# A change to a kernel

A Trainium2 kernel in raw Bass. Each change is traced through the code before it is run; then its result is given, and at the end why.

## The inputs

From the reference program:

~~~python
kernel_name = 'mk_adj_preln_d2_adj_512_12f1bc'
~~~

The reference program's inputs, by name, type and shape:

~~~text
x: float32 [64, 256, 512]
adj: float32 [256, 256]
L0_gnn_Wq: float32 [512, 512]
L0_gnn_bq: float32 [512]
L0_gnn_Wk: float32 [512, 512]
L0_gnn_bk: float32 [512]
L0_gnn_Wv: float32 [512, 512]
L0_gnn_bv: float32 [512]
L1_gnn_Wq: float32 [512, 512]
L1_gnn_Wk: float32 [512, 512]
L1_gnn_Wv: float32 [512, 512]
~~~

## The kernel

This version passes the check below.

~~~python
import concourse.bass as bass
from concourse import mybir
from contextlib import ExitStack
def adjacency_attention_two_layers(
    nc: bass.Bass,
    x: bass.AP,
    adj: bass.AP,
    wq0: bass.AP,
    bq0: bass.AP,
    wk0: bass.AP,
    bk0: bass.AP,
    wv0: bass.AP,
    bv0: bass.AP,
    wq1: bass.AP,
    wk1: bass.AP,
    wv1: bass.AP,
    out: bass.AP,
):
    fp32 = mybir.dt.float32
    fp16 = mybir.dt.float16
    ALU = mybir.AluOpType
    ACT = mybir.ActivationFunctionType
    GRAPHS, N, D = x.shape
    HEADS, HD = 8, 64
    P = 128
    PAIRS = GRAPHS // 2
    TOK = 2 * N
    TILES = TOK // P
    NT = N // P
    KT = D // P
    UNITS = 2 * HEADS
    EPS = 1e-5
    WS = 32.0
    QS = -WS * HD ** -0.5
    SCORE = -1.0 / (QS * WS * HD ** 0.5)
    MASK = 1.0e9 / SCORE
    SPLIT = ((0, 0), (0, 1), (1, 0))
    BIG = 3.0e38
    RING = 4
    SLOTS = [("q", 0, 0), ("rel", 1, 2), ("k", 0, 0), ("v", 0, 0), ("v", 1, 0), ("out", 0, 2), ("v", 2, 0),
             ("v", 3, 0), ("out", 1, 2), ("q", 1, 0), ("out", 2, 2), ("k", 1, 0), ("out", 3, 2), ("q", 2, 0),
             ("k", 2, 0), ("rv", 0, 1), ("rv", 1, 1), ("q", 3, 0), ("rv", 2, 1), ("rv", 3, 1), ("rq", 0, 1),
             ("rq", 1, 1), ("rq", 2, 1), ("rq", 3, 1), ("k", 3, 0), ("rel", 0, 1)]
    PERIOD = len(SLOTS)
    SCORED = [5, 13, 19, 26]
    MASKED = [5, 8, 13, 16, 19, 22, 26, 28]
    MULTIPLIED = [9, 10, 12, 13, 17, 18, 20, 21, 23, 24, 26, 27, 29, 30, 31, 32]
    BESIDE = {1: [("squares", 0, 2), ("rel_scale", 0, 2)],
              2: [("residual", 2, 1), ("rel_split", 0, 2)],
              4: [("squares", 1, 2), ("rel_scale", 1, 2)],
              5: [("rel_split", 1, 2)],
              8: [("residual", 3, 1)],
              9: [("ln1_stats", 0, 1), ("ln1_stats", 1, 1)],
              10: [("ln1_stats", 2, 1), ("ln1_stats", 3, 1), ("ln1_power", 0, 1)],
              12: [("ln1_scale", 0, 1), ("ln1_apply", 0, 1), ("ln1_split", 0, 1), ("ln1_apply", 1, 1),
                   ("ln1_split", 1, 1), ("ln1_apply", 2, 1), ("ln1_split", 2, 1), ("ln1_apply", 3, 1),
                   ("ln1_split", 3, 1), ("ln0_stats", 0, -1), ("ln0_stats", 1, -1)],
              13: [("ln0_stats", 2, -1), ("ln0_stats", 3, -1), ("ln0_power", 0, -1)],
              16: [("ln0_scale", 0, -1)],
              17: [("residual", 0, 0)],
              18: [("ln0_apply", 0, -1), ("ln0_split", 0, -1), ("ln0_apply", 1, -1), ("ln0_split", 1, -1)],
              21: [("ln0_apply", 2, -1), ("ln0_split", 2, -1)],
              23: [("residual", 1, 0)],
              24: [("ln0_apply", 3, -1), ("ln0_split", 3, -1)]}
    LOADS = {13: [("x_res", 0, 0), ("x_res", 1, 0)], 14: [("x_res", 2, 0), ("x_res", 3, 0)],
             1: [("x_in", 0, -1), ("x_in", 1, -1)], 2: [("x_in", 2, -1), ("x_in", 3, -1)]}
    def on(at, steps):
        return [(kind, n, slot // PERIOD) for slot, kind, n in steps if slot % PERIOD == at]
    FIRST = [(slot, 2 * j) for j, slot in enumerate(MASKED)]
    SECOND = [(slot + 1, 2 * j + 1) for j, slot in enumerate(MASKED)]
    BY_UNIT = sorted(FIRST + SECOND)
    ENDED = [slot + 1 for slot in MASKED[1::2]]
    def tensor_slot(at):
        return (on(at, [(slot, "scores", m) for m, slot in enumerate(SCORED)]) + [SLOTS[at]]
                + on(at, [(slot, "pv", n) for n, slot in enumerate(MULTIPLIED)]))
    def other_slot(at):
        steps = on(at, [(slot + 1, "norm", m) for m, slot in enumerate(MULTIPLIED[3::4])])
        kind, n, back = SLOTS[at - 1]
        before = [(kind, n, back + (at == 0))]
        if kind == "v":
            steps += before
        steps += on(at, [(slot, "mask", n) for slot, n in FIRST])
        if kind != "v":
            steps += before
        steps += on(at, [(slot - 1, "mask", n) for slot, n in SECOND])
        steps += on(at, [(slot + 1, "inverse", m) for m, slot in enumerate(ENDED)])
        steps += BESIDE.get(at, [])
        for slot, n in BY_UNIT:
            steps += on(at, [(slot, "exp", n), (slot, "split", n)])
        return steps + LOADS.get(at, [])
    TENSOR_PLAN = [step for at in range(PERIOD) for step in tensor_slot(at)]
    PLAN = [step for at in range(PERIOD) for step in other_slot(at)]
    TURNS = PAIRS + 2
    PROJECT = [(kind, n) for kind, n, _ in SLOTS if kind in ("q", "k", "v")]
    RELATE = [(kind, n) for back in (1, 2) for kind, n, b in SLOTS if b == back]
    HALVED = [st for st in RELATE if st[0] in ("rq", "rv")]
    NPC, NRC, NRH = len(PROJECT), len(RELATE), len(HALVED)
    REL_LAST = RELATE.index(("rel", 1)) + 1
    SETUP = [st for st in RELATE if st[0] in ("rq", "rv") or st == ("rel", 0)]
    NSETUP = len(SETUP)
    def pairs(plan):
        for turn in range(TURNS):
            for kind, n, back in plan:
                if kind in ("rv", "rq", "rel") and turn - back == -1 and (kind, n) in SETUP:
                    yield "setup_" + kind, n, turn - back
                elif 0 <= turn - back < PAIRS:
                    yield kind, n, turn - back
    KINDS = ("q", "k", "v", "rv", "rq", "rel", "out", "setup_rv", "setup_rq", "setup_rel")
    PRODUCTS = [step for step in pairs(TENSOR_PLAN) if step[0] in KINDS]
    BANKS = 3
    BANK = {step: i % BANKS for i, step in enumerate(PRODUCTS)}
    IN_BANK_BEFORE = dict(zip(PRODUCTS[BANKS:], PRODUCTS))
    def unit(u):
        return u // 4, (u % 4) // 2, u % 2
    xv = x.rearrange("(n g) (t p) d -> n p (g t) d", g=2, p=P)
    ov = out.rearrange("(n g) (t p) d -> n p (g t) d", g=2, p=P)
    ctx = ExitStack()
    with ctx:
        def sb(name, shape, dt=fp32):
            return ctx.enter_context(nc.sbuf_tensor(name, shape, dt))
        def bank(name, shape):
            return ctx.enter_context(nc.psum_tensor(name, shape, fp32))
        def sem(name):
            return ctx.enter_context(nc.semaphore(name))
        wq = sb("wq", [P, 2, KT, D], fp16)
        wk = sb("wk", [P, 2, KT, D], fp16)
        wv = sb("wv", [P, 2, KT, D], fp16)
        wm = sb("wm", [P, 2, KT, D], fp16)
        wvt = sb("wvt", [P, 2, KT, D], fp16)
        bq = sb("bq", [P, KT])
        bk = sb("bk", [P, KT])
        bv = sb("bv", [P, D])
        ident = sb("ident", [P, P])
        mask = sb("mask", [P, NT, N])
        adj_t = sb("adj_t", [P, NT, N])
        half = sb("half", [P, TILES])
        x_in = sb("x_in", [P, TILES, D])
        h = sb("h", [P, 2, D])
        h_halves = sb("h_halves", [P, TILES, 2, D], fp16)
        h0t = sb("h0t", [P, 2, 2, KT, TOK], fp16)
        q_st = sb("q_st", [P, KT, 2, TOK], fp16)
        k_st = sb("k_st", [P, KT, 2, TOK], fp16)
        v_sum = sb("v_sum", [P, 2, D])
        v = sb("v", [P, 2, 2, TILES, D], fp16)
        x_res = sb("x_res", [P, 2, TILES, D])
        masked = sb("masked", [P, 2, NT, N])
        neg_max = sb("neg_max", [P, 2, NT])
        probs = sb("probs", [P, 2, NT, N])
        halves = sb("halves", [P, RING, 2, NT * N], fp16)
        row_sum = sb("row_sum", [P, 2, TILES, 2])
        row_inv = sb("row_inv", [P, 2, TILES, 2])
        probs_t = sb("probs_t", [P, RING, 2, NT, NT, P], fp16)
        attn = sb("attn", [P, 2, TILES * 2, HD])
        h1t = sb("h1t", [P, 2, KT, TOK], fp16)
        rq = sb("rq", [P, 2, KT, TOK], fp16)
        rv = sb("rv", [P, 2, TILES, D], fp16)
        rel = sb("rel", [P, 2, NT, N])
        rel_halves = sb("rel_halves", [P, 2, 2, NT * N], fp16)
        rel_t = sb("rel_t", [P, 2, 2, NT, NT, P], fp16)
        sq_sum = sb("sq_sum", [P, 2, NT])
        sq_pow = sb("sq_pow", [P, 2, NT])
        sq_work = sb("sq_work", [P, NT])
        rel_inv = sb("rel_inv", [P, 2, NT])
        result = sb("result", [P, 2, D])
        adj_in = result[:, 0, :].rearrange("p (t n) -> p t n", t=NT)
        stats = sb("stats", [P, 2, TILES, 6])
        moments = sb("moments", [P, 2, TILES, 2])
        var = sb("var", [P, 2, TILES])
        guess = sb("guess", [P, 2, TILES])
        ln_work = sb("ln_work", [P, 2, TILES])
        rstd = sb("rstd", [P, 2, TILES])
        shift = sb("shift", [P, 2, TILES])
        S = [bank(f"S{i}", [P, NT, N]) for i in range(4)]
        O = bank("O", [P, TILES * 2, HD])
        B = [bank(f"B{i}", [P, TOK]) for i in range(BANKS)]
        x_loaded = [sem(f"x_loaded{t}") for t in range(TILES)]
        res_loaded = [sem(f"res_loaded{i}") for i in range(2)]
        w_loaded = [sem(f"w_loaded{i}") for i in range(6)]
        small_loaded = sem("small_loaded")
        adj_loaded = sem("adj_loaded")
        stored = [sem(f"stored{i}") for i in range(2)]
        consts_ready = sem("consts_ready")
        ident_zero = sem("ident_zero")
        w_high = sem("w_high")
        w_low = sem("w_low")
        scaled = sem("scaled")
        setup_product = sem("setup_product")
        setup_high = sem("setup_high")
        setup_done = sem("setup_done")
        p_product = sem("p_product")
        p_high = sem("p_high")
        p_done = sem("p_done")
        v_low = sem("v_low")
        scored = sem("scored")
        maxed = sem("maxed")
        exped = sem("exped")
        halved_high = sem("halved_high")
        halved_low = sem("halved_low")
        turned = [sem(f"turned{i}") for i in range(RING)]
        summed = sem("summed")
        inverted = sem("inverted")
        normed = sem("normed")
        residual = sem("residual")
        settled = sem("settled")
        r_product = sem("r_product")
        r_high = sem("r_high")
        r_done = sem("r_done")
        squared = sem("squared")
        rel_guess = sem("rel_guess")
        rel_steps = sem("rel_steps")
        rel_scale = sem("rel_scale")
        rel_high = sem("rel_high")
        rel_low = sem("rel_low")
        rel_turned = [sem(f"rel_turned{i}") for i in range(2)]
        ln_steps = [sem(f"ln_steps{i}") for i in range(2)]
        ln_var = [sem(f"ln_var{i}") for i in range(2)]
        ln_guess = [sem(f"ln_guess{i}") for i in range(2)]
        ln_scale = [sem(f"ln_scale{i}") for i in range(2)]
        ln_done = [sem(f"ln_done{i}") for i in range(2)]
        h_high = [sem(f"h_high{i}") for i in range(2)]
        h_low = [sem(f"h_low{i}") for i in range(2)]
        h_turned = [[sem(f"h_turned{i}_{t}") for t in range(TILES)] for i in range(2)]
        block = ctx.enter_context(nc.Block())
        def as_weight(buffer):
            return buffer[:, :, :, :].rearrange("p a k t -> p (a k t)").bitcast(fp32)\
                                     .rearrange("p (k t) -> p k t", k=KT)
        stage = [as_weight(rv), as_weight(rq), x_res[:, 1, :, :]]
        def need(eng, semaphore, value):
            if value > 0:
                eng.wait_ge(semaphore, value)
        @block.sync
        def _(sp):
            def turn_h(layer, n, pair):
                sp.wait_ge(h_low[layer], TILES * pair + n + 1)
                dst = h0t[:, pair % 2] if layer == 0 else h1t
                cols = dst[:, :, :, n * P:(n + 1) * P].rearrange("p a k t -> p (a k) t")
                sp.dma_start_transpose(cols, h_halves[:, n, :, :].rearrange("p a d -> p (a d)"))\
                    .then_inc(h_turned[layer][n], 16)
            for t in range(TILES):
                sp.dma_start(x_in[:, t, :], xv[0][:, t, :]).then_inc(x_loaded[t], 16)
            sp.dma_start(stage[0], wq0.rearrange("(t p) n -> p t n", p=P)).then_inc(w_loaded[0], 16)
            sp.dma_start(adj_in, adj.rearrange("(t p) n -> p t n", p=P)).then_inc(adj_loaded, 16)
            for n in range(TILES):
                turn_h(0, n, 0)
            for n, w in enumerate((wv1, wq1, wk1)):
                sp.wait_ge(w_low, n + 1)
                sp.dma_start(stage[n], w.rearrange("(t p) n -> p t n", p=P)).then_inc(w_loaded[3 + n], 16)
            for kind, n, p in pairs(PLAN):
                if kind == "x_in" and p > 0:
                    sp.wait_ge(ln_done[0], TILES * (p - 1) + n + 1)
                    sp.dma_start(x_in[:, n, :], xv[p][:, n, :]).then_inc(x_loaded[n], 16)
                elif kind == "x_res":
                    if p == 1 and n == 0:
                        sp.wait_ge(setup_done, NSETUP)
                    need(sp, r_done, NRC * (p - 2) + RELATE.index(("out", n)) + 1)
                    sp.dma_start(x_res[:, p % 2, n, :], xv[p][:, n, :]).then_inc(res_loaded[p % 2], 16)
                elif kind == "split":
                    sp.wait_ge(halved_low, UNITS * p + n + 1)
                    sp.dma_start_transpose(
                        probs_t[:, n % RING, :, :, :, :].rearrange("p h i j q -> p (h i j) q"),
                        halves[:, n % RING, :, :].rearrange("p h k -> p (h k)")).then_inc(turned[n % RING], 16)
                elif kind == "ln0_split" and p > 0:
                    need(sp, p_product, NPC * (p - 1))
                    turn_h(0, n, p)
                elif kind == "ln1_split":
                    if p > 0:
                        sp.wait_ge(r_product, NRC * (p - 1) + REL_LAST)
                    turn_h(1, n, p)
                elif kind == "rel_split":
                    sp.wait_ge(rel_low, 2 * p + n + 1)
                    need(sp, r_product, NRC * p)
                    sp.dma_start_transpose(
                        rel_t[:, n, :, :, :, :].rearrange("p h i j q -> p (h i j) q"),
                        rel_halves[:, n, :, :].rearrange("p h k -> p (h k)")).then_inc(rel_turned[n], 16)
                elif kind == "out":
                    sp.wait_ge(r_done, NRC * p + RELATE.index(("out", n)) + 1)
                    sp.dma_start(ov[p][:, n, :], result[:, n % 2, :]).then_inc(stored[n % 2], 16)
            for i in range(2):
                sp.wait_ge(stored[i], 16 * PAIRS * TILES // 2)
        @block.gpsimd
        def _(pool):
            nc.gpsimd.memset(ident[:, :], 0.0).then_inc(ident_zero, 1)
            nc.gpsimd.memset(half[:, :], -0.5).then_inc(consts_ready, 1)
            pool.wait_ge(ident_zero, 1)
            nc.gpsimd.affine_select(out=ident[:, :], in_=ident[:, :], compare_op=ALU.not_equal, fill=1.0,
                                    base=0, pattern=[[-1, P]], channel_multiplier=1).then_inc(consts_ready, 1)
            pool.wait_ge(consts_ready, 2)
            def ln_power(layer, count):
                pool.wait_ge(ln_var[layer], count)
                nc.gpsimd.tensor_tensor(guess[:, layer, :], var[:, layer, :], half[:, :],
                                        ALU.pow).then_inc(ln_guess[layer], 1)
            def h_low_half(layer, n, pair):
                pool.wait_ge(h_high[layer], TILES * pair + n + 1)
                nc.gpsimd.tensor_tensor(h_halves[:, n, 1, :], h[:, n % 2, :],
                                        h_halves[:, n, 0, :], ALU.subtract).then_inc(h_low[layer], 1)
            ln_power(0, 1)
            for n in range(TILES):
                h_low_half(0, n, 0)
            for kind, n, p in pairs(PLAN):
                if kind == "v":
                    pool.wait_ge(p_high, NPC * p + PROJECT.index((kind, n)) + 1)
                    nc.gpsimd.tensor_tensor(v[:, p % 2, 1, n, :], v_sum[:, n % 2, :], v[:, p % 2, 0, n, :],
                                            ALU.subtract).then_inc(v_low, 1)
                elif kind == "split":
                    pool.wait_ge(halved_high, UNITS * p + n + 1)
                    nc.gpsimd.tensor_tensor(halves[:, n % RING, 1, :],
                                            probs[:, n % 2, :, :].rearrange("p t n -> p (t n)"),
                                            halves[:, n % RING, 0, :], ALU.subtract).then_inc(halved_low, 1)
                elif kind == "ln0_power" and p > 0:
                    ln_power(0, p + 1)
                elif kind == "ln1_power":
                    ln_power(1, p + 1)
                elif kind == "ln0_split" and p > 0:
                    h_low_half(0, n, p)
                elif kind == "ln1_split":
                    h_low_half(1, n, p)
                elif kind == "residual":
                    if n == 0:
                        pool.wait_ge(res_loaded[p % 2], 16 * TILES * (p // 2 + 1))
                    pool.wait_ge(normed, KT * p + n + 1)
                    cols = x_res[:, p % 2, :, n * P:(n + 1) * P]
                    nc.gpsimd.tensor_tensor(cols, cols,
                                            attn[:, n % 2, :, :].rearrange("p (t e) d -> p t (e d)", e=2),
                                            ALU.add).then_inc(residual, 1)
                elif kind == "rel_scale":
                    pool.wait_ge(squared, 2 * p + n + 1)
                    nc.gpsimd.tensor_tensor(sq_pow[:, n, :], sq_sum[:, n, :], half[:, 0:NT],
                                            ALU.pow).then_inc(rel_guess, 1)
        @block.scalar
        def _(act):
            act.dma_start(bq[:, :], bq0.rearrange("(m p) -> p m", p=P),
                          allow_slow_non_contiguous=True).then_inc(small_loaded, 16)
            act.dma_start(bk[:, :], bk0.rearrange("(m p) -> p m", p=P),
                          allow_slow_non_contiguous=True).then_inc(small_loaded, 16)
            act.dma_start(bv[:, :], bv0.partition_broadcast(P)).then_inc(small_loaded, 16)
            def ln_apply(layer, src, n, pair, before, count):
                act.wait_ge(ln_scale[layer], pair + 1)
                if n >= 2:
                    act.wait_ge(h_low[layer], TILES * pair + n - 1)
                else:
                    need(act, before, count)
                nc.scalar.activation(h[:, n % 2, :], src[:, n, :], ACT.Relu, scale=rstd[:, layer, n:n + 1],
                                     bias=shift[:, layer, n:n + 1]).then_inc(ln_done[layer], 1)
            def h_high_half(layer, n, pair, before, count):
                act.wait_ge(ln_done[layer], TILES * pair + n + 1)
                need(act, before, count)
                nc.scalar.activation(h_halves[:, n, 0, :], h[:, n % 2, :],
                                     ACT.Copy).then_inc(h_high[layer], 1)
            def weight_high(n, w, scale):
                act.wait_ge(w_loaded[n], 16)
                nc.scalar.activation(w[:, 0, :, :], stage[n], ACT.Copy, scale=scale).then_inc(w_high, 1)
            for n in range(2):
                ln_apply(0, x_in, n, 0, h_low[0], 0)
            for n in range(2):
                h_high_half(0, n, 0, h_turned[0][n], 0)
            act.dma_start(stage[1], wk0.rearrange("(t p) n -> p t n", p=P)).then_inc(w_loaded[1], 16)
            weight_high(0, wq, QS)
            for n in range(2, 4):
                ln_apply(0, x_in, n, 0, h_low[0], 0)
            for n in range(2, 4):
                h_high_half(0, n, 0, h_turned[0][n], 0)
            act.dma_start(stage[2], wv0.rearrange("(t p) n -> p t n", p=P)).then_inc(w_loaded[2], 16)
            weight_high(1, wk, WS)
            weight_high(2, wv, WS)
            act.wait_ge(scaled, 1)
            def setup_high_half(step, bank_):
                kind, n = step
                c = SETUP.index(step)
                if kind != "rel":
                    act.wait_ge(setup_product, c + 1)
                    dst = (wm if kind == "rq" else wvt)[:, 0, n, :]
                    nc.scalar.activation(dst, bank_[:, :], ACT.Copy, scale=WS).then_inc(setup_high, 1)
            for kind, n, p in pairs(PLAN):
                if kind in ("q", "k"):
                    c = PROJECT.index((kind, n))
                    act.wait_ge(p_product, NPC * p + c + 1)
                    if p > 0:
                        act.wait_ge(scored, UNITS * (p - 1) + 4 * n + 4)
                    dst, b = (q_st, bq) if kind == "q" else (k_st, bk)
                    nc.scalar.activation(dst[:, n, 0, :], B[BANK[kind, n, p]][:, :], ACT.Identity,
                                         bias=b[:, n:n + 1]).then_inc(p_high, 1)
                elif kind == "v":
                    need(act, summed, UNITS * (p - 1))
                    act.wait_ge(p_done, NPC * p + PROJECT.index((kind, n)) + 1)
                    nc.scalar.activation(v[:, p % 2, 0, n, :], v_sum[:, n % 2, :], ACT.Copy).then_inc(p_high, 1)
                elif kind == "exp":
                    m, g, e = unit(n)
                    act.wait_ge(maxed, UNITS * p + n + 1)
                    need(act, halved_low, UNITS * p + n - 1)
                    if n % 4 == 0:
                        need(act, inverted, KT * p + m - 1)
                    for i in range(NT):
                        ins = nc.scalar.activation(probs[:, n % 2, i, :], masked[:, n % 2, i, :], ACT.Exp,
                                                   bias=neg_max[:, n % 2, i:i + 1], scale=-1.0,
                                                   accum_out=row_sum[:, m % 2, g * NT + i, e:e + 1])
                    ins.then_inc(exped, 1)
                elif kind == "split":
                    act.wait_ge(exped, UNITS * p + n + 1)
                    need(act, summed, UNITS * p + n - RING + 1)
                    nc.scalar.activation(halves[:, n % RING, 0, :],
                                         probs[:, n % 2, :, :].rearrange("p t n -> p (t n)"),
                                         ACT.Copy).then_inc(halved_high, 1)
                elif kind in ("setup_rq", "setup_rv", "setup_rel"):
                    setup_high_half((kind[6:], n), B[BANK[kind, n, p]])
                elif kind in ("rq", "rv"):
                    c = RELATE.index((kind, n))
                    act.wait_ge(r_product, NRC * p + c + 1)
                    dst = (rq if kind == "rq" else rv)[:, 0, n, :]
                    nc.scalar.activation(dst, B[BANK[kind, n, p]][:, :], ACT.Copy).then_inc(r_high, 1)
                elif kind == "squares":
                    act.wait_ge(r_done, NRC * p + RELATE.index(("rel", n)) + 1)
                    need(act, rel_turned[n], 16 * p)
                    dump = rel_halves[:, n, :, :].rearrange("p a k -> p (a k)").bitcast(fp32)
                    for i in range(NT):
                        ins = nc.scalar.activation(dump[:, i * N:(i + 1) * N], rel[:, n, i, :], ACT.Square,
                                                   accum_out=sq_sum[:, n, i:i + 1])
                    ins.then_inc(squared, 1)
                elif kind == "rel_split":
                    act.wait_ge(rel_scale, 2 * p + n + 1)
                    act.wait_ge(squared, 2 * p + n + 1)
                    for i in range(NT):
                        ins = nc.scalar.activation(rel_halves[:, n, 0, i * N:(i + 1) * N], rel[:, n, i, :],
                                                   ACT.Copy, scale=rel_inv[:, n, i:i + 1])
                    ins.then_inc(rel_high, 1)
                elif kind == "ln0_apply" and p > 0:
                    ln_apply(0, x_in, n, p, h_low[p > 1], TILES * max(p - 2, 0) + n + 3)
                elif kind == "ln0_split" and p > 0:
                    h_high_half(0, n, p, h_turned[p > 1][n], 16 * max(p - 1, 1))
                elif kind == "ln1_apply":
                    ln_apply(1, x_res[:, p % 2, :, :], n, p, h_low[0], TILES * min(p + 1, PAIRS - 1) + n + 3)
                elif kind == "ln1_split":
                    h_high_half(1, n, p, h_turned[0][n], 16 * min(p + 2, PAIRS))
        @block.vector
        def _(dve):
            def settle():
                dve.sem_inc(settled, 1)
            def refine(value, y, work, result_, done, steps, base):
                nc.vector.tensor_tensor(work, y, value, ALU.mult).then_inc(steps, 1)
                dve.wait_ge(steps, base + 1)
                nc.vector.tensor_tensor(work, work, y, ALU.mult).then_inc(steps, 1)
                dve.wait_ge(steps, base + 2)
                nc.vector.tensor_scalar(work, work, -0.5, 1.5, ALU.mult, ALU.add).then_inc(steps, 1)
                dve.wait_ge(steps, base + 3)
                nc.vector.tensor_tensor(result_, y, work, ALU.mult).then_inc(done, 1)
            LN_STEPS = 6
            def ln_stats(layer, src, t, count):
                base = LN_STEPS * (count - 1)
                ins = nc.vector.bn_stats(stats[:, layer, t, :], src[:, t, :])
                if t < TILES - 1:
                    return
                ins.then_inc(ln_steps[layer], 1)
                dve.wait_ge(ln_steps[layer], base + 1)
                settle()
                for t in range(TILES):
                    ins = nc.vector.bn_aggr(moments[:, layer, t, :], stats[:, layer, t, :])
                ins.then_inc(ln_steps[layer], 1)
                dve.wait_ge(ln_steps[layer], base + 2)
                nc.vector.tensor_scalar(var[:, layer, :], moments[:, layer, :, 1], EPS, None,
                                        ALU.add).then_inc(ln_var[layer], 1)
            def ln_scales(layer, count):
                base = LN_STEPS * (count - 1)
                dve.wait_ge(ln_guess[layer], count)
                refine(var[:, layer, :], guess[:, layer, :], ln_work[:, layer, :], rstd[:, layer, :],
                       ln_steps[layer], ln_steps[layer], base + 2)
                dve.wait_ge(ln_steps[layer], base + LN_STEPS)
                nc.vector.scalar_tensor_tensor(shift[:, layer, :], moments[:, layer, :, 0], -1.0,
                                               rstd[:, layer, :], ALU.mult, ALU.mult).then_inc(ln_scale[layer], 1)
            for t in range(TILES):
                dve.wait_ge(x_loaded[t], 16)
                ln_stats(0, x_in, t, 1)
            ln_scales(0, 1)
            for n, (w, scale) in enumerate(((wq, QS), (wk, WS), (wv, WS))):
                dve.wait_ge(w_high, n + 1)
                nc.vector.scalar_tensor_tensor(w[:, 1, :, :].rearrange("p t n -> p (t n)"),
                                               stage[n].rearrange("p t n -> p (t n)"), scale,
                                               w[:, 0, :, :].rearrange("p t n -> p (t n)"),
                                               ALU.mult, ALU.subtract).then_inc(w_low, 1)
            dve.wait_ge(small_loaded, 48)
            for b, scale in ((bq, QS), (bk, WS), (bv, WS)):
                ins = nc.vector.tensor_scalar(b[:, :], b[:, :], scale, None, ALU.mult)
            dve.wait_ge(adj_loaded, 16)
            nc.vector.tensor_scalar(mask[:, :, :], adj_in, 0.0, MASK,
                                    ALU.is_equal, ALU.mult).then_inc(scaled, 1)
            dve.wait_ge(scaled, 1)
            def setup_low_half(step, bank_):
                kind, n = step
                c = SETUP.index(step)
                if kind == "rel":
                    dve.wait_ge(setup_product, c + 1)
                    nc.vector.tensor_copy(adj_t[:, :, :].rearrange("p t n -> p (t n)"),
                                          bank_[:, :]).then_inc(setup_done, 1)
                else:
                    dve.wait_ge(setup_high, c + 1 - (c > SETUP.index(("rel", 0))))
                    w = wm if kind == "rq" else wvt
                    nc.vector.scalar_tensor_tensor(w[:, 1, n, :], bank_[:, :], WS, w[:, 0, n, :],
                                                   ALU.mult, ALU.subtract).then_inc(setup_done, 1)
            for kind, n, p in pairs(PLAN):
                if kind in ("q", "k"):
                    c = PROJECT.index((kind, n))
                    dve.wait_ge(p_high, NPC * p + c + 1)
                    dst, b = (q_st, bq) if kind == "q" else (k_st, bk)
                    nc.vector.scalar_tensor_tensor(dst[:, n, 1, :], B[BANK[kind, n, p]][:, :], b[:, n:n + 1],
                                                   dst[:, n, 0, :], ALU.add, ALU.subtract).then_inc(p_done, 1)
                elif kind == "v":
                    c = PROJECT.index((kind, n))
                    dve.wait_ge(p_product, NPC * p + c + 1)
                    need(dve, v_low, TILES * p + n - 1)
                    nc.vector.tensor_tensor(v_sum[:, n % 2, :], B[BANK[kind, n, p]][:, :], bv[:, :],
                                            ALU.add).then_inc(p_done, 1)
                elif kind == "mask":
                    dve.wait_ge(scored, UNITS * p + n - n % 2 + 2)
                    need(dve, exped, UNITS * p + n - 1)
                    settle()
                    for i in range(NT):
                        ins = nc.vector.tensor_tensor_reduce(
                            out=masked[:, n % 2, i, :], in0=S[n % 4][:, i, :], in1=mask[:, i, :],
                            scale=SCORE, scalar=BIG, op0=ALU.add, op1=ALU.min,
                            accum_out=neg_max[:, n % 2, i:i + 1])
                    ins.then_inc(maxed, 1)
                elif kind == "inverse":
                    dve.wait_ge(exped, UNITS * p + 4 * n + 4)
                    nc.vector.reciprocal(row_inv[:, n % 2, :, :], row_sum[:, n % 2, :, :]).then_inc(inverted, 1)
                elif kind == "norm":
                    dve.wait_ge(summed, UNITS * p + 4 * n + 4)
                    dve.wait_ge(inverted, KT * p + n + 1)
                    need(dve, residual, KT * p + n - 1)
                    inv = row_inv[:, n % 2, :, :].rearrange("p t e -> p (t e)")
                    nc.vector.scalar_tensor_tensor(attn[:, n % 2, :, :], O[:, :, :], 1.0 / WS,
                                                   inv.unsqueeze(2).broadcast_to([P, TILES * 2, HD]),
                                                   ALU.mult, ALU.mult).then_inc(normed, 1)
                elif kind in ("setup_rq", "setup_rv", "setup_rel"):
                    setup_low_half((kind[6:], n), B[BANK[kind, n, p]])
                elif kind in ("rq", "rv"):
                    c = RELATE.index((kind, n))
                    dve.wait_ge(r_high, NRH * p + HALVED.index((kind, n)) + 1)
                    dst = rq if kind == "rq" else rv
                    nc.vector.tensor_tensor(dst[:, 1, n, :], B[BANK[kind, n, p]][:, :], dst[:, 0, n, :],
                                            ALU.subtract).then_inc(r_done, 1)
                elif kind == "rel":
                    c = RELATE.index((kind, n))
                    dve.wait_ge(r_product, NRC * p + c + 1)
                    need(dve, rel_low, 2 * (p - 1) + n + 1)
                    nc.vector.tensor_tensor(rel[:, n, :, :], B[BANK[kind, n, p]][:, :].rearrange("p (t n) -> p t n", t=NT),
                                            adj_t[:, :, :], ALU.mult).then_inc(r_done, 1)
                elif kind == "rel_split":
                    dve.wait_ge(rel_high, 2 * p + n + 1)
                    for i in range(NT):
                        cols = slice(i * N, (i + 1) * N)
                        ins = nc.vector.scalar_tensor_tensor(rel_halves[:, n, 1, cols], rel[:, n, i, :],
                                                             rel_inv[:, n, i:i + 1], rel_halves[:, n, 0, cols],
                                                             ALU.mult, ALU.subtract)
                    ins.then_inc(rel_low, 1)
                elif kind == "out":
                    c = RELATE.index((kind, n))
                    dve.wait_ge(r_product, NRC * p + c + 1)
                    need(dve, stored[n % 2], 16 * (2 * p + n // 2))
                    nc.vector.scalar_tensor_tensor(result[:, n % 2, :], B[BANK[kind, n, p]][:, :], 1.0 / WS,
                                                   x_res[:, p % 2, n, :], ALU.mult, ALU.add).then_inc(r_done, 1)
                elif kind == "rel_scale":
                    dve.wait_ge(rel_guess, 2 * p + n + 1)
                    refine(sq_sum[:, n, :], sq_pow[:, n, :], sq_work[:, :], rel_inv[:, n, :], rel_scale,
                           rel_steps, 6 * p + 3 * n)
                elif kind == "ln0_stats" and p > 0:
                    dve.wait_ge(x_loaded[n], 16 * (p + 1))
                    ln_stats(0, x_in, n, p + 1)
                elif kind == "ln0_scale" and p > 0:
                    ln_scales(0, p + 1)
                elif kind == "ln1_stats":
                    if n == 0:
                        dve.wait_ge(residual, KT * (p + 1))
                    ln_stats(1, x_res[:, p % 2, :, :], n, p + 1)
                elif kind == "ln1_scale":
                    ln_scales(1, p + 1)
        @block.tensor
        def _(pe):
            def product(dst, left, right, pairs):
                for n, (i, j) in enumerate(pairs):
                    ins = nc.tensor.matmul(dst, left(i), right(j), start=(n == 0), stop=(n == len(pairs) - 1))
                return ins
            over_features = [((h1_, k), (h2_, k)) for k in range(KT) for h1_, h2_ in SPLIT]
            def col(n, size=P):
                return slice(n * size, (n + 1) * size)
            pe.wait_ge(consts_ready, 2)
            def free_bank(kind, n, p):
                before = IN_BANK_BEFORE.get((kind, n, p))
                if before is None:
                    return
                kind, n, p = before
                if kind in ("q", "k", "v"):
                    pe.wait_ge(p_done, NPC * p + PROJECT.index((kind, n)) + 1)
                elif p < 0:
                    pe.wait_ge(setup_done, SETUP.index((kind[6:], n)) + 1)
                else:
                    pe.wait_ge(r_done, NRC * p + RELATE.index((kind, n)) + 1)
            def setup_chunk(step, dst):
                kind, n = step
                if kind == "rq":
                    if n == 0:
                        pe.wait_ge(w_loaded[4], 16)
                        pe.wait_ge(w_loaded[5], 16)
                    for k in range(KT):
                        ins = nc.tensor.matmul(dst[:, :], stage[1][:, k, col(n)], stage[2][:, k, :],
                                               start=(k == 0), stop=(k == KT - 1))
                elif kind == "rv":
                    if n == 0:
                        pe.wait_ge(w_loaded[3], 16)
                    for k in range(KT):
                        ins = nc.tensor.transpose(dst[:, col(k)], stage[0][:, k, col(n)], ident[:, :])
                else:
                    pe.wait_ge(adj_loaded, 16)
                    for i in range(NT):
                        for j in range(NT):
                            ins = nc.tensor.transpose(dst[:, i * N + j * P:i * N + (j + 1) * P],
                                                      adj_in[:, j, col(i)], ident[:, :])
                ins.then_inc(setup_product, 1)
            for kind, n, p in pairs(TENSOR_PLAN):
                if kind in ("q", "k", "v"):
                    c = PROJECT.index((kind, n))
                    dst = B[BANK[kind, n, p]]
                    free_bank(kind, n, p)
                    if kind == "v":
                        if p == 0 and n == 0:
                            pe.wait_ge(w_low, 3)
                        ins = product(dst[:, :], lambda i: h0t[:, p % 2, i[0], i[1], col(n)],
                                      lambda j: wv[:, j[0], j[1], :], over_features)
                    else:
                        if p == 0 and n == 0:
                            pe.wait_ge(w_low, 1 if kind == "q" else 2)
                        if (kind, n) == PROJECT[0]:
                            for t in range(TILES):
                                pe.wait_ge(h_turned[0][t], 16 * (p + 1))
                        w = wq if kind == "q" else wk
                        ins = product(dst[:, :], lambda i: w[:, i[0], i[1], col(n)],
                                      lambda j: h0t[:, p % 2, j[0], j[1], :], over_features)
                    ins.then_inc(p_product, 1)
                elif kind == "scores":
                    pe.wait_ge(p_done, NPC * p + PROJECT.index(("k", n)) + 1)
                    need(pe, maxed, UNITS * p + 4 * n)
                    for g in range(2):
                        for i in range(NT):
                            for t, (hq, hk) in enumerate(SPLIT):
                                for e in range(2):
                                    own = col(e, HD)
                                    ins = nc.tensor.matmul(S[2 * g + e][:, i, :], q_st[own, n, hq, col(g * NT + i)],
                                                           k_st[own, n, hk, col(g, N)], start=(t == 0),
                                                           stop=(t == len(SPLIT) - 1))
                        ins.then_inc(scored, 2)
                elif kind == "pv":
                    m, g, e = unit(n)
                    if n in (0, 2):
                        pe.wait_ge(v_low, TILES * p + n + 2)
                    if n % 4 == 0:
                        need(pe, normed, KT * p + m)
                    pe.wait_ge(turned[n % RING], 16 * (p * UNITS // RING + n // RING + 1))
                    for i in range(NT):
                        ins = product(O[:, (g * NT + i) * 2 + e, :],
                                      lambda k: probs_t[:, n % RING, k[0], i, k[1], :],
                                      lambda k: v[:, p % 2, k[0], g * NT + k[1], col(2 * m + e, HD)],
                                      [((h1_, j), (h2_, j)) for j in range(NT) for h1_, h2_ in SPLIT])
                    ins.then_inc(summed, 1)
                elif kind in ("setup_rq", "setup_rv", "setup_rel"):
                    free_bank(kind, n, p)
                    setup_chunk((kind[6:], n), B[BANK[kind, n, p]])
                elif kind in ("rq", "rv", "rel", "out"):
                    c = RELATE.index((kind, n))
                    dst = B[BANK[kind, n, p]]
                    if p == 0 and c == 0:
                        pe.wait_ge(setup_done, NSETUP)
                    free_bank(kind, n, p)
                    if kind == "rq":
                        ins = product(dst[:, :], lambda i: wm[:, i[0], i[1], col(n)],
                                      lambda j: h1t[:, j[0], j[1], :], over_features)
                    elif kind == "rv":
                        pe.wait_ge(h_turned[1][n], 16 * (p + 1))
                        ins = product(dst[:, :], lambda i: h1t[:, i[0], i[1], col(n)],
                                      lambda j: wvt[:, j[0], j[1], :], over_features)
                    elif kind == "rel":
                        if n == 0:
                            pe.wait_ge(r_done, NRC * p + RELATE.index(("rq", KT - 1)) + 1)
                        for i in range(NT):
                            ins = product(dst[:, col(i, N)], lambda k: rq[:, k[0], k[1], col(n * NT + i)],
                                          lambda k: h1t[:, k[0], k[1], col(n, N)], over_features)
                    else:
                        g, i = n // NT, n % NT
                        if i == 0:
                            pe.wait_ge(rel_turned[g], 16 * (p + 1))
                            pe.wait_ge(r_done, NRC * p + RELATE.index(("rv", g * NT + NT - 1)) + 1)
                        ins = product(dst[:, :], lambda k: rel_t[:, g, k[0], i, k[1], :],
                                      lambda k: rv[:, k[0], g * NT + k[1], :],
                                      [((h1_, j), (h2_, j)) for j in range(NT) for h1_, h2_ in SPLIT])
                    ins.then_inc(r_product, 1)
_INS = ['x', 'adj', 'L0_gnn_Wq', 'L0_gnn_bq', 'L0_gnn_Wk', 'L0_gnn_bk', 'L0_gnn_Wv', 'L0_gnn_bv',
        'L1_gnn_Wq', 'L1_gnn_Wk', 'L1_gnn_Wv']
def kernel(**inputs):
    import numpy as _np
    import concourse.bacc as _bacc
    from concourse import mybir as _mybir
    from concourse.bass_utils import run_bass_kernel_spmd as _run
    nc = _bacc.Bacc("TRN2", target_bir_lowering=False, num_devices=1)
    arrays, args = {}, []
    for name in _INS:
        a = _np.ascontiguousarray(inputs[name])
        arrays[f"in_{name}_dram"] = a
        args.append(nc.dram_tensor(f"in_{name}_dram", a.shape, _mybir.dt.from_np(a.dtype), kind="ExternalInput").ap())
    shape = inputs['x'].shape
    args.append(nc.dram_tensor("out_0_dram", shape, _mybir.dt.float32, kind="ExternalOutput").ap())
    adjacency_attention_two_layers(nc, *args)
    r = _run(nc, [arrays], core_ids=[0])
    return r.results[0]["out_0_dram"]
~~~

## The check

Each version is built for the chip and then run in the instruction-level simulator with its race detector on. The run must end, and the outputs must be finite and agree with the reference within bounds. A version can fail by a data race, a semaphore race, a deadlock, NaN or inf, wrong values, a read of memory that it has not written, or a refusal by the build. The simulator fills memory that was never written with NaN and refuses most reads of bytes that still belong to an earlier tile.

## Change 1, to the kernel above

~~~diff
--- before.py
+++ after.py
@@ -37,14 +37,14 @@
     SPLIT = ((0, 0), (0, 1), (1, 0))
     BIG = 3.0e38
     RING = 4
-    SLOTS = [("q", 0, 0), ("rel", 1, 2), ("k", 0, 0), ("v", 0, 0), ("v", 1, 0), ("out", 0, 2), ("v", 2, 0),
+    SLOTS = [("v", 0, 0), ("rel", 1, 2), ("v", 1, 0), ("q", 0, 0), ("k", 0, 0), ("out", 0, 2), ("v", 2, 0),
              ("v", 3, 0), ("out", 1, 2), ("q", 1, 0), ("out", 2, 2), ("k", 1, 0), ("out", 3, 2), ("q", 2, 0),
              ("k", 2, 0), ("rv", 0, 1), ("rv", 1, 1), ("q", 3, 0), ("rv", 2, 1), ("rv", 3, 1), ("rq", 0, 1),
              ("rq", 1, 1), ("rq", 2, 1), ("rq", 3, 1), ("k", 3, 0), ("rel", 0, 1)]
     PERIOD = len(SLOTS)
-    SCORED = [5, 13, 19, 26]
-    MASKED = [5, 8, 13, 16, 19, 22, 26, 28]
-    MULTIPLIED = [9, 10, 12, 13, 17, 18, 20, 21, 23, 24, 26, 27, 29, 30, 31, 32]
+    SCORED = [6, 13, 19, 26]
+    MASKED = [6, 9, 13, 16, 19, 22, 26, 28]
+    MULTIPLIED = [10, 11, 13, 14, 17, 18, 20, 21, 23, 24, 26, 27, 29, 30, 31, 32]
     BESIDE = {1: [("squares", 0, 2), ("rel_scale", 0, 2)],
               2: [("residual", 2, 1), ("rel_split", 0, 2)],
               4: [("squares", 1, 2), ("rel_scale", 1, 2)],
@@ -238,12 +238,11 @@
                     .then_inc(h_turned[layer][n], 16)
             for t in range(TILES):
                 sp.dma_start(x_in[:, t, :], xv[0][:, t, :]).then_inc(x_loaded[t], 16)
-            sp.dma_start(stage[0], wq0.rearrange("(t p) n -> p t n", p=P)).then_inc(w_loaded[0], 16)
             sp.dma_start(adj_in, adj.rearrange("(t p) n -> p t n", p=P)).then_inc(adj_loaded, 16)
             for n in range(TILES):
                 turn_h(0, n, 0)
             for n, w in enumerate((wv1, wq1, wk1)):
-                sp.wait_ge(w_low, n + 1)
+                sp.wait_ge(w_low, 2 * n + 2)
                 sp.dma_start(stage[n], w.rearrange("(t p) n -> p t n", p=P)).then_inc(w_loaded[3 + n], 16)
             for kind, n, p in pairs(PLAN):
                 if kind == "x_in" and p > 0:
@@ -328,6 +327,12 @@
                                             ALU.pow).then_inc(rel_guess, 1)
         @block.scalar
         def _(act):
+            act.wait_ge(x_loaded[1], 16)
+            for n, w in enumerate((wv0, wq0, wk0)):
+                rows = w.rearrange("(t p) n -> p t n", p=P)
+                for part in range(2):
+                    ts = slice(2 * part, 2 * part + 2)
+                    act.dma_start(stage[n][:, ts, :], rows[:, ts, :]).then_inc(w_loaded[n], 16)
             act.dma_start(bq[:, :], bq0.rearrange("(m p) -> p m", p=P),
                           allow_slow_non_contiguous=True).then_inc(small_loaded, 16)
             act.dma_start(bk[:, :], bk0.rearrange("(m p) -> p m", p=P),
@@ -347,21 +352,21 @@
                 nc.scalar.activation(h_halves[:, n, 0, :], h[:, n % 2, :],
                                      ACT.Copy).then_inc(h_high[layer], 1)
             def weight_high(n, w, scale):
-                act.wait_ge(w_loaded[n], 16)
-                nc.scalar.activation(w[:, 0, :, :], stage[n], ACT.Copy, scale=scale).then_inc(w_high, 1)
+                for part in range(2):
+                    ts = slice(2 * part, 2 * part + 2)
+                    act.wait_ge(w_loaded[n], 16 * (part + 1))
+                    nc.scalar.activation(w[:, 0, ts, :], stage[n][:, ts, :], ACT.Copy, scale=scale).then_inc(w_high, 1)
             for n in range(2):
                 ln_apply(0, x_in, n, 0, h_low[0], 0)
             for n in range(2):
                 h_high_half(0, n, 0, h_turned[0][n], 0)
-            act.dma_start(stage[1], wk0.rearrange("(t p) n -> p t n", p=P)).then_inc(w_loaded[1], 16)
-            weight_high(0, wq, QS)
+            weight_high(0, wv, WS)
             for n in range(2, 4):
                 ln_apply(0, x_in, n, 0, h_low[0], 0)
             for n in range(2, 4):
                 h_high_half(0, n, 0, h_turned[0][n], 0)
-            act.dma_start(stage[2], wv0.rearrange("(t p) n -> p t n", p=P)).then_inc(w_loaded[2], 16)
-            weight_high(1, wk, WS)
-            weight_high(2, wv, WS)
+            weight_high(1, wq, QS)
+            weight_high(2, wk, WS)
             act.wait_ge(scaled, 1)
             def setup_high_half(step, bank_):
                 kind, n = step
@@ -469,12 +474,14 @@
                 dve.wait_ge(x_loaded[t], 16)
                 ln_stats(0, x_in, t, 1)
             ln_scales(0, 1)
-            for n, (w, scale) in enumerate(((wq, QS), (wk, WS), (wv, WS))):
-                dve.wait_ge(w_high, n + 1)
-                nc.vector.scalar_tensor_tensor(w[:, 1, :, :].rearrange("p t n -> p (t n)"),
-                                               stage[n].rearrange("p t n -> p (t n)"), scale,
-                                               w[:, 0, :, :].rearrange("p t n -> p (t n)"),
-                                               ALU.mult, ALU.subtract).then_inc(w_low, 1)
+            for n, (w, scale) in enumerate(((wv, WS), (wq, QS), (wk, WS))):
+                for part in range(2):
+                    ts = slice(2 * part, 2 * part + 2)
+                    dve.wait_ge(w_high, 2 * n + part + 1)
+                    nc.vector.scalar_tensor_tensor(w[:, 1, ts, :].rearrange("p t n -> p (t n)"),
+                                                   stage[n][:, ts, :].rearrange("p t n -> p (t n)"), scale,
+                                                   w[:, 0, ts, :].rearrange("p t n -> p (t n)"),
+                                                   ALU.mult, ALU.subtract).then_inc(w_low, 1)
             dve.wait_ge(small_loaded, 48)
             for b, scale in ((bq, QS), (bk, WS), (bv, WS)):
                 ins = nc.vector.tensor_scalar(b[:, :], b[:, :], scale, None, ALU.mult)
@@ -618,15 +625,14 @@
                     c = PROJECT.index((kind, n))
                     dst = B[BANK[kind, n, p]]
                     free_bank(kind, n, p)
+                    if p == 0 and n == 0:
+                        pe.wait_ge(w_low, 2 * ("v", "q", "k").index(kind) + 2)
                     if kind == "v":
-                        if p == 0 and n == 0:
-                            pe.wait_ge(w_low, 3)
+                        pe.wait_ge(h_turned[0][n], 16 * (p + 1))
                         ins = product(dst[:, :], lambda i: h0t[:, p % 2, i[0], i[1], col(n)],
                                       lambda j: wv[:, j[0], j[1], :], over_features)
                     else:
-                        if p == 0 and n == 0:
-                            pe.wait_ge(w_low, 1 if kind == "q" else 2)
-                        if (kind, n) == PROJECT[0]:
+                        if ("v", TILES - 1) not in PROJECT[:c]:
                             for t in range(TILES):
                                 pe.wait_ge(h_turned[0][t], 16 * (p + 1))
                         w = wq if kind == "q" else wk
~~~

### Trace

1. Hunks in order.
- SLOTS: "v" 0 and "v" 1 move ahead of "q" 0 and "k" 0. This alters PROJECT, PRODUCTS, BANK and IN_BANK_BEFORE (PSUM B0..B2).
- SCORED, MASKED, MULTIPLIED: the first entries move one slot later (S, O, masked, probs_t).
- SP: the wq0 load leaves. The second-layer loads wait for `w_low` 2n+2.
- ACT start: a wait on `x_loaded[1]`, then six half loads into `stage[n]`, two per `w_loaded[n]`. The old wk0 and wv0 loads leave.
- `weight_high`: two halves, waits 16 and 32, order wv, wq, wk, with `w_high` reaching 6.
- DVE: low halves are split the same way, with `w_low` reaching 6.
- PE: `w_low` waits become 2, 4, 6. Each v waits for its own `h_turned[0][n]`. The all-tile wait applies to q or k placed before v 3.

2. Stage mapping. Loads put wv0, wq0, wk0 in `stage[0..2]`. ACT calls are (0, wv, WS), (1, wq, QS), (2, wk, WS), and DVE enumerates the same order and scales. The bytes are read under the right names. A half is `stage[n][:, 0:2, :]` or `[:, 2:4, :]`, and KT = 4, so the halves cover the weight exactly.

3. Do the second-layer loads overwrite a stage too early? SP waits for `w_low` at 2, 4 and 6. DVE increments once per half, after `w_high` 2n+part+1, which ACT raises on completion of its read. At 2, both engines have finished with `stage[0]`, and 4 and 6 do the same for the others. This closes for reads by ACT and DVE, provided each ACT half really read landed data.

4. Does each ACT half read landed data? The loop issues `act.dma_start(stage[n][:, ts, :], rows[:, ts, :]).then_inc(w_loaded[n], 16)` for part 0 and then part 1 with no wait between them. For n = 0 both transfers are in flight on `w_loaded[0]`. The consumer does `act.wait_ge(w_loaded[n], 16 * (part + 1))`, so part 0 reads `stage[0][:, 0:2, :]` at value 16.

5. What can make up that 16? Each transfer has 128 partitions outermost, so 16 DMA engines take part and each posts +1 when its own share lands. The page "DMA: Bandwidth & Descriptors" of the Trainium skill says that two in-flight DMAs sharing a semaphore can satisfy the first one's wait with early completions of the second, leaving part of the first stale. For example, 12 increments from part 0 and 4 from part 1 give 16 while four engines' shares of part 0 are missing. Issue on one queue does not repair this, since completion is not FIFO per issuing engine.

6. Might an intervening wait close it? Between the loads and `weight_high(0, ...)`, ACT runs the bias loads, `ln_apply` and `h_high_half`. Their waits are on `ln_scale`, `ln_done` and others fed by x_in loads and DVE, none on `w_loaded`. Time passes, but no line orders part 0's completion before part 1's increments. The same holds for n = 1 and n = 2. The part-1 wait at 32 is sound, since it needs the whole of both transfers.

7. Do the older shared counters have the same shape? `small_loaded` has three loads and its only wait is 48, the total. `res_loaded` is waited at 64 per pair of that parity, the total so far. `stored[n % 2]` gets its next store only after DVE waited for the prior one. `x_loaded[t]` and `h_turned[..][t]` are one per tile. Only the new `w_loaded[0..2]` have an intermediate value waited on with two transfers outstanding.

8. PE weights. At p = 0, v 0 waits for `w_low` 2, q 0 for 4, k 0 for 6. These equal the completed low halves of wv, wq, wk. Each is also behind both ACT halves through `w_high`.

9. h0t reads. PROJECT is v0, v1, q0, k0, v2, and so on. v0 waits tile 0 and v1 tile 1. For q0, `("v", 3) not in PROJECT[:2]` is true, so all four tiles are waited at 16(p+1); k0 likewise. q1 follows v3 and inherits the waits. Rewrites by `turn_h(0, n, p)` for p ≥ 2 wait for `p_product` NPC*(p-1), which covers every read of pair p-2. Closed.

10. Score timing. k 0 is evacuated in other_slot(5), and scores 0 run at PE slot 6 after `p_done` for k 0. Masks 0 and 1 are placed in slot 6, with exps in 6 and 7. Masks 2 and 3 come in slot 9, with exps in 9 and 10. Scores 1 at slot 13 need `maxed` 4, available by then.

11. Ring and pv. v 3 is produced at slot 7, so `v_low` for pv 0 (slot 10) and pv 2 (slot 13) can be reached. Split 4 in slot 13 needs `summed` 1 (PE slot 10), split 5 in slot 14 needs 2 (slot 11), split 6 in slot 16 needs 3 (slot 13), and split 7 in slot 17 needs 4 (slot 14). The norm of head pair 0 lands in slot 15, before pv 4 at 17 and residual 0 at 17. No cycle appears.

12. v at the start of turn p: ACT waits for `summed` 16(p-1), and pair p-2's last pv is slot 32, which is slot 6 of turn p-1. That is already past. Banks are freed through `p_done`, `setup_done` or `r_done` using indices recomputed from the new SLOTS, so counts and placement agree.

13. Weighing. Schedule, banks, stages and counts hold. The fault is the wait for 16 on `w_loaded[n]`, with increments of two unordered DMAs able to meet it, and it occurs on the first weight before any product. A detector should report it on every schedule. The unprotected read of stage behind it would be the data-race form of the same flaw, but the ambiguous wait is the direct description. The forecast is a semaphore race on `w_loaded[0]`.

Verdict before the run: it fails with a semaphore race (chance of passing: 5 in 100).

### Result

The version failed with a semaphore race.

~~~text
SemaphoreRace: Activation (I-5154) waits for semaphore $106 w_loaded0 >= 16, which can be met by Activation (I-5136) (incremented it to 16) and also by Activation (I-5137) (incremented it to 32): on hardware the wait may pass after either.
~~~

## Trying a fix

Steps 4 and 5 found it: I-5136 and I-5137 are the two wv0 half loads, and either can complete the 16 awaited on `w_loaded0` ($106). The halves for n = 1 and 2 share the flaw. Each half needs its own count, which also keeps the split.

~~~diff
--- before.py
+++ after.py
@@ -176,5 +176,5 @@
         x_loaded = [sem(f"x_loaded{t}") for t in range(TILES)]
         res_loaded = [sem(f"res_loaded{i}") for i in range(2)]
-        w_loaded = [sem(f"w_loaded{i}") for i in range(6)]
+        w_loaded = [sem(f"w_loaded{i}") for i in range(9)]
         small_loaded = sem("small_loaded")
         adj_loaded = sem("adj_loaded")
@@ -333,5 +333,5 @@
                 for part in range(2):
                     ts = slice(2 * part, 2 * part + 2)
-                    act.dma_start(stage[n][:, ts, :], rows[:, ts, :]).then_inc(w_loaded[n], 16)
+                    act.dma_start(stage[n][:, ts, :], rows[:, ts, :]).then_inc(w_loaded[n + 6 * part], 16)
             act.dma_start(bq[:, :], bq0.rearrange("(m p) -> p m", p=P),
                           allow_slow_non_contiguous=True).then_inc(small_loaded, 16)
@@ -355,5 +355,5 @@
                 for part in range(2):
                     ts = slice(2 * part, 2 * part + 2)
-                    act.wait_ge(w_loaded[n], 16 * (part + 1))
+                    act.wait_ge(w_loaded[n + 6 * part], 16)
                     nc.scalar.activation(w[:, 0, ts, :], stage[n][:, ts, :], ACT.Copy, scale=scale).then_inc(w_high, 1)
             for n in range(2):
~~~

Each half load becomes the only increment of its semaphore, so 16 means that half has landed. Indices 0 to 2 and 6 to 8 serve the halves, while 3 to 5 keep the second-layer loads. The printed list grows from 75 to 78 semaphores, and `w_loaded0` at $106 leaves room. Stage overwrites still follow both halves through `w_high` and `w_low`. The remaining risk is a fault in the moved schedule that the early stop hid. Chance of passing: 88 in 100.

The patched version passed the check.

The run confirms that a semaphore per half removes the race and that the moved schedule passes behind it; it was not run on a chip. The patch cures the fault: each wait on a first-layer weight has one load as its source. No wait between the loads is added, so they may still overlap and the split is kept. The price is three more semaphores. The second-layer loads already had one each and need no mending.

## Why change 1 failed

The deciding rule is in the message: a wait must not be meetable by different increments that nothing orders. The Trainium skill's "DMA: Bandwidth & Descriptors" gives the physical reason: engines post their increments independently, and a queue does not complete in order.

The original kernel had one load per `w_loaded[n]`, so 16 was its full count. By that page a chip could be harmed too; that is not run.

The trace in hindsight. The forecast was right, and steps 4 and 5 decided it. Step 6 is false in detail: it puts the waits before `weight_high(0, ...)` on "`ln_scale`, `ln_done` and others fed by x_in loads and DVE". For n = 0 and 1 the other counts are 0 and `need` skips them, leaving `ln_scale` 1 and `ln_done` 1 and 2, and ACT itself raises `ln_done`. The conclusion, that none orders the loads, stands. The first result settles that the checker objects to the first wait on `w_loaded0`; the stale read of step 5 is not run. That result did not test the schedule counts in steps 9 to 12. The patched version keeps the schedule and passed, which agrees with them.

To carry over. When one DMA is split into parts that are consumed separately, check that each part has its own semaphore, that the wait is for the total of all transfers in flight, or that the later part's increments are ordered after the wait for the earlier part or after that part's own increments. With none of these, an intermediate multiple of 16 does not identify which part has landed.
